# A change to a kernel

A Trainium2 kernel in raw Bass. Each change is traced through the code before it is run; then its result is given, and at the end why.

## The inputs

From the reference program:

~~~python
kernel_name = 'mk_macaron_d1_jaxref_r4_a3cb0b'
~~~

The reference program's inputs, by name, type and shape:

~~~text
L0_attn_x: float32 [2, 2048, 256]
L0_attn_Wq: float32 [256, 256]
L0_attn_bq: float32 [256]
L0_attn_Wk: float32 [256, 1024]
L0_attn_bk: float32 [1024]
L0_attn_Wv: float32 [256, 1024]
L0_attn_bv: float32 [1024]
L0_attn_Wo: float32 [1024, 256]
L0_attn_bo: float32 [256]
L0_attn_Wc: float32 [16, 64]
L0_ffn_W_r: float32 [256, 256]
L0_ffn_W_k: float32 [256, 256]
L0_ffn_W_v: float32 [256, 256]
L0_ffn_mu_r: float32 [256]
L0_ffn_mu_k: float32 [256]
~~~

## The kernel

This version passes the check below. Parts that the changes do not touch are left out, as marked.

~~~python
import concourse.bass as bass
from concourse import mybir
from contextlib import ExitStack
def macaron_block(nc, x, out, ffn_wr, ffn_wk, ffn_wv, mu_r, mu_k, wq, bq, wk_t, bk, wc_t, wv, bv, wo, bo,
                  qk_scratch, shift_scratch, den_scratch, rden_scratch):
    fp32, bf16, i32 = mybir.dt.float32, mybir.dt.bfloat16, mybir.dt.int32
    ALU, ACT, AX = mybir.AluOpType, mybir.ActivationFunctionType, mybir.AxisListType
    P = 128
    C = wq.shape[2]
    BATCH = qk_scratch.shape[0]
    T = x.shape[0] // BATCH
    KT = C // P
    CH = 512
    NCH = T // CH
    BPC = CH // P
    NBLK = T // P
    HEADS, LAT = 16, 64
    HD = C // HEADS
    PAIRS = HEADS // 2
    SLOTS = 6
    QROWS = SLOTS * HD + 1
    SCALE = LAT ** -0.5
    EPS = 1e-5
    SAFE = 35.0 / SCALE
    MARGIN = 1.01
    MASKED = -3.0e38
    UNITS = []
# ... lines 28 to 30 left out
    NU = len(UNITS)
    FIRST = [u for u in range(NU) if u == 0 or UNITS[u - 1][0] != UNITS[u][0]]
    LAST = [u for u in range(NU) if u == NU - 1 or UNITS[u + 1][0] != UNITS[u][0]]
    DIAG = [sum(UNITS[v][3] for v in range(u)) for u in range(NU)]
    NDIAG = NCH * BPC
    NP_BUF = 4
    PV_LAG = 3
    GROUPS = NCH // 2
    assert NU % NP_BUF == 0 and NU % 2 == 0
    ctx = ExitStack()
    with ctx:
        def sb(name, shape, dt=fp32):
            return ctx.enter_context(nc.sbuf_tensor(name, shape, dt))
        def sem(name):
            return ctx.enter_context(nc.semaphore(name))
# ... lines 46 to 57 left out
        tri = sb("tri", [P, P])
# ... lines 59 to 64 left out
        flag = sb("flag", [1, 1], i32)
        qs = [sb(f"qs{i}", [P, 2, T], bf16) for i in range(2)]
        ks = [sb(f"ks{i}", [P, 2, T], bf16) for i in range(2)]
        vb = [sb(f"vb{i}", [P, NBLK, P]) for i in range(2)]
        probs = [sb(f"probs{i}", [P, 2, CH]) for i in range(NP_BUF)]
# ... lines 70 to 73 left out
        def view(t, k, n, shape):
            flat = t[:].rearrange("p a b -> p (a b)")[:, 2 * k:2 * (k + n)].bitcast(fp32)
            return flat.rearrange("p (a b) -> p a b", a=shape[0])
        W = CH * KT
# ... lines 78 to 95 left out
        pa, pb, pc, pd = (ctx.enter_context(nc.psum_tensor(n, [P, 2, CH], fp32)) for n in ("pa", "pb", "pc", "pd"))
        scores = [pa, pb]
        banks = [t[:, i, :] for t in (pa, pb, pc, pd) for i in range(2)]
# ... lines 99 to 101 left out
        out_stored = [sem(f"out_stored{c}") for c in range(NCH)]
# ... lines 103 to 105 left out
        xnt_made, xnt_copied = sem("xnt_made"), sem("xnt_copied")
        mixed = sem("mixed")
        gate_made, gate_ready = sem("gate_made"), sem("gate_ready")
        k_made, k_relu, kact_ready = sem("k_made"), sem("k_relu"), sem("kact_ready")
        ffn_made, ffn_read, ffn_added = sem("ffn_made"), sem("ffn_read"), sem("ffn_added")
# ... lines 111 to 113 left out
        q_saved, k_saved = sem("q_saved"), sem("k_saved")
# ... lines 115 to 117 left out
        over_ready, over_counted, flag_ready = sem("over_ready"), sem("over_counted"), sem("flag_ready")
        pair_loaded = [sem(f"pair_loaded{i}") for i in range(2)]
# ... lines 120 to 122 left out
        den_sent, den_back, rden_made, rden_sent, rden_back = (
            sem("den_sent"), sem("den_back"), sem("rden_made"), sem("rden_sent"), sem("rden_back"))
        y_scaled, bo_added, o_made, o_added = sem("y_scaled"), sem("bo_added"), sem("o_made"), sem("o_added")
        g_loaded, g_scored, g_read, g_max, g_sent = (
            sem("g_loaded"), sem("g_scored"), sem("g_read"), sem("g_max"), sem("g_sent"))
        LN_TURNS, FFN_TURNS, VT = 3 * NCH, 2 * NCH, BPC * 2
        def ln(b, st, c):
            return b * LN_TURNS + (st * NCH + c)
        def ff(b, w, c):
            return b * FFN_TURNS + (w * NCH + c)
        def wait_alone(eng, s, count):
            eng.wait_ge(s, count)
            eng.sem_inc(waited, 1)
        block = ctx.enter_context(nc.Block())
        @block.sync
        def _(sp):
            sp.dma_start(wk_raw, wk_t).then_inc(wk_loaded, 16)
            sp.dma_start(b_k_raw[:], bk).then_inc(wk_loaded, 16)
            sp.wait_ge(wc_zeroed, 1)
            for i in range(2):
                sp.dma_start(wc_pair[i * LAT:(i + 1) * LAT, i * HD:(i + 1) * HD], wc_t).then_inc(wc_loaded, 16)
            for dst, src in ((w_r, ffn_wr), (w_k, ffn_wk), (w_v, ffn_wv), (mur, mu_r), (muk, mu_k), (w_q, wq),
                             (b_q, bq), (w_val, wv), (w_o, wo)):
                sp.dma_start(dst[:], src).then_inc(w_loaded, 16)
            sp.dma_start(b_val[:], bv.to_broadcast([P, HEADS * LAT])).then_inc(w_loaded, 16)
            sp.dma_start(b_o[:], bo.to_broadcast([P, C])).then_inc(w_loaded, 16)
            def load_pair(b, p, par):
                def head_rows_of(what, part):
                    src = qk_scratch[b, what, part, bass.ds(p * (2 * HD), 2 * HD), :]
                    return src.rearrange("(h d) t -> d h t", h=2)
                for s, (qp, kp) in enumerate(((0, 0), (0, 1), (0, 2), (1, 0), (1, 1), (2, 0))):
                    sp.dma_start(qs[par][s * HD:(s + 1) * HD, :, :], head_rows_of(0, qp)).then_inc(pair_loaded[par], 16)
                    sp.dma_start(ks[par][s * HD:(s + 1) * HD, :, :], head_rows_of(1, kp)).then_inc(pair_loaded[par], 16)
                src = shift_scratch[b, bass.ds(p * 2, 2), :].rearrange("(o h) t -> o h t", o=1)
                sp.dma_start(qs[par][QROWS - 1:QROWS, :, :], src).then_inc(pair_loaded[par], 16)
                sp.dma_start(vb[par][:].rearrange("p a b -> p (a b)"),
                             slots[:, bass.ds(p, 1), :].rearrange("p o n -> p (o n)")).then_inc(pair_loaded[par], 16)
            def reciprocals(n):
                for g in range(GROUPS):
                    sp.wait_ge(den_copied, n * GROUPS + (2 + g + 1))
                    sp.dma_start(den_scratch[g], den[0:P:32, g, :]).then_inc(den_sent, 16)
                sp.wait_ge(den_sent, n * (16 * GROUPS) + 16 * GROUPS)
                sp.dma_start(den_c[:], den_scratch.rearrange("g r (a c) -> (g r a) c", c=2 * T // P)).then_inc(den_back, 16)
                sp.wait_ge(rden_made, n + 1)
                sp.dma_start(rden_scratch.rearrange("g r (a c) -> (g r a) c", c=2 * T // P), rden_c[:]).then_inc(rden_sent, 16)
                sp.wait_ge(rden_sent, n * 16 + 16)
                sp.wait_ge(y_scaled, n)
                for h in range(2):
                    src = rden_scratch.rearrange("g (c h) n -> h (g c) n", h=2)[h:h + 1]
                    sp.dma_start(rden[h * LAT:(h + 1) * LAT, :, :],
                                 src.to_broadcast([LAT, NCH, CH])).then_inc(rden_back, 16)
            with sp.Fori(0, BATCH) as b:
                for c in range(NCH):
                    sp.wait_ge(out_stored[c], b * 16)
                    if c == 0:
                        pass
                    rows = x[bass.ds(b * T + c * CH, CH), :].rearrange("(n p) c -> p n c", p=P)
                    sp.dma_start(x_sb[:, c * BPC:(c + 1) * BPC, :], rows).then_inc(x_loaded[c], 16)
                for c in range(NCH):
                    for what, parts, split, saved in ((0, q_parts, q_split, q_saved), (1, k_parts, k_split, k_saved)):
                        sp.wait_ge(split, b * NCH + (c + 1))
                        dst = qk_scratch[b, what, :, :, c * CH:(c + 1) * CH].rearrange("s (f p) t -> p (s f) t", p=P)
                        sp.dma_start(dst, parts.rearrange("p s f t -> p (s f) t")).then_inc(saved, 16)
                sp.wait_ge(shift_ready, b + 1)
                sp.dma_start(shift_scratch[b], shift).then_inc(shift_saved, 16)
                wait_alone(sp, q_saved, b * (16 * NCH) + 16 * NCH)
                wait_alone(sp, k_saved, b * (16 * NCH) + 16 * NCH)
                wait_alone(sp, shift_saved, b * 16 + 16)
                wait_alone(sp, v_stored, b * (NCH * VT) + NCH * VT)
                wait_alone(sp, valued, b * (PAIRS * NU) + NP_BUF)
                for par in range(2):
                    load_pair(b, par, par)
                with sp.Fori(0, PAIRS // 2) as pp:
                    for par in range(2):
# ... lines 197 to 203 left out
                for c in range(NCH):
                    sp.wait_ge(ffn_added, ff(b, 1, c) + 1)
                    rows = out[bass.ds(b * T + c * CH, CH), :].rearrange("(n p) c -> p n c", p=P)
                    sp.dma_start(rows, x_sb[:, c * BPC:(c + 1) * BPC, :]).then_inc(out_stored[c], 16)
            for c in range(NCH):
                sp.wait_ge(out_stored[c], 16 * BATCH)
            sp.wait_ge(rden_back, 32 * PAIRS * BATCH)
        @block.tensor
        def _(pe):
            mm = nc.tensor.matmul
            def transposes(b, st, c):
                pe.wait_ge(xn_ready, ln(b, st, c) + 1)
                pe.wait_ge(xnt_copied, ln(b, st, c))
                if st == 2 and c == 0:
                    pe.wait_ge(o_added, b * NBLK + (NBLK - 6))
                for ft in range(KT):
                    for i in range(BPC):
                        last = nc.tensor.transpose(pa[:, ft, i * P:(i + 1) * P], xn[c % 2][:, i, ft * P:(ft + 1) * P],
                                                   ident[:])
                last.then_inc(xnt_made, 1)
            def ffn(b, w):
                st = 2 * w
                transposes(b, st, 0)
                for c in range(NCH):
                    pe.wait_ge(mixed, ff(b, w, c) + 1)
                    pe.wait_ge(gate_ready, ff(b, w, c))
                    if w == 1 and c == 0:
                        pe.wait_ge(o_added, b * NBLK + (NBLK - 2))
                    for i in range(BPC):
                        for kt in range(KT):
                            last = mm(pc[:, i // 2, (i % 2) * C:(i % 2 + 1) * C], x_r[c % 2][:, kt, i * P:(i + 1) * P],
                                      w_r[:, kt, :], start=kt == 0, stop=kt == KT - 1)
                    last.then_inc(gate_made, 1)
                    pe.wait_ge(k_relu, ff(b, w, c))
                    for mt in range(KT):
                        for kt in range(KT):
                            last = mm(pb[:, mt, :], w_k[:, kt, mt * P:(mt + 1) * P], x_k[c % 2][:, kt, :],
                                      start=kt == 0, stop=kt == KT - 1)
                    last.then_inc(k_made, 1)
                    if c + 1 < NCH:
                        transposes(b, st, c + 1)
                    pe.wait_ge(kact_ready, ff(b, w, c) + 1)
                    pe.wait_ge(ffn_read, ff(b, w, c))
                    if w == 1 and c == 0:
                        pe.wait_ge(o_added, b * NBLK + NBLK)
                    for i in range(BPC):
                        for kt in range(KT):
                            last = mm(pd[:, i // 2, (i % 2) * C:(i % 2 + 1) * C], kact[c % 2][:, kt, i * P:(i + 1) * P],
                                      w_v[:, kt, :], start=kt == 0, stop=kt == KT - 1)
                    last.then_inc(ffn_made, 1)
            def projections(b):
                transposes(b, 1, 0)
                for c in range(NCH):
                    turn = b * NCH + c
                    pe.wait_ge(xnt_copied, ln(b, 1, c) + 1)
                    if c == 0:
                        pe.wait_ge(k_relu, ff(b, 0, NCH - 1) + 1)
                        pe.wait_ge(gate_ready, ff(b, 0, NCH - 1) + 1)
                        pe.wait_ge(ffn_read, ff(b, 0, NCH - 1) + 1)
                    else:
                        pe.wait_ge(norms_read, turn)
                    xt = xnt[c % 2][:, :, 1:CH + 1]
                    for dst, wt, made in ((pb, w_q, q_made), (pc, w_kc, kp_made)):
                        if dst is pc and c > 0:
                            pe.wait_ge(kp_copied, turn)
                        for mt in range(KT):
                            for kt in range(KT):
                                last = mm(dst[:, mt, :], wt[:, kt, mt * P:(mt + 1) * P], xt[:, kt, :],
                                          start=kt == 0, stop=kt == KT - 1)
                        last.then_inc(made, 1)
                    for i in range(VT):
                        if i == VT // 2 and c + 1 < NCH:
                            transposes(b, 1, c + 1)
                        if c > 0 or i > 1:
                            pe.wait_ge(v_stored, turn * VT + (i - 1))
                        blk, half = i // 2, i % 2
                        for kt in range(KT):
                            last = mm(pd[:, i % 2, :], xt[:, kt, blk * P:(blk + 1) * P],
                                      w_val[:, kt, half * CH:(half + 1) * CH], start=kt == 0, stop=kt == KT - 1)
                        last.then_inc(v_made, 1)
                    pe.wait_ge(squares, turn * 2 + 2)
                    for what in range(2):
                        for ft in range(KT):
                            last = mm(pb[0:HEADS, what, :], head_rows[:, ft, :], sq[what][:, ft, :],
                                      start=ft == 0, stop=ft == KT - 1)
                    last.then_inc(norms_made, 1)
                pe.wait_ge(over_ready, b + 1)
                wait_alone(pe, norms_read, (b + 1) * NCH)
                mm(pb[0:1, 0, 0:1], over[:], ones[0:HEADS, 0:1], start=True, stop=True).then_inc(over_counted, 1)
            def score(n, par, u):
                c, j, off, _ = UNITS[u]
                pe.wait_ge(exped, n * NU + (u + 1))
                for h in range(2):
                    last = mm(scores[u % 2][:, h, off:], ks[par][0:QROWS, h, j * P:(j + 1) * P],
                              qs[par][0:QROWS, h, c * CH + off:(c + 1) * CH], start=True, stop=True)
                last.then_inc(scored, 1)
# ... lines 300 to 311 left out
            def denominators(n, g):
                last_unit = LAST[2 * g + 1]
                pe.wait_ge(summed, n * NU + (last_unit + NP_BUF + 1))
                pe.wait_ge(den_copied, n * GROUPS + (g + 1))
                for r in range(4):
                    last = mm(pd[32 * r:32 * (r + 1), g, :], ones[:], acc[2 * g + r // 2][:, r % 2, :],
                              start=True, stop=True)
                last.then_inc(den_made, 1)
# ... lines 320 to 337 left out
            with pe.Fori(0, BATCH) as b:
                ffn(b, 0)
                projections(b)
                wait_alone(pe, ones_rows, b * 2 + 2)
                with pe.Fori(0, PAIRS // 2) as pp:
                    n0 = b * PAIRS + pp * 2
                    for s in range(2 * NU + PV_LAG):
                        if s < 2 * NU:
                            par, u = divmod(s, NU)
                            if u == 0:
                                pe.wait_ge(pair_loaded[par], (b * (PAIRS // 2) + pp) * (16 * 14) + 16 * 14)
                            score(n0 + par, par, u)
                        v = s - PV_LAG
# ... lines 351 to 356 left out
                for half in range(2):
                    for p in range(PAIRS):
                        if half == 0:
                            pe.wait_ge(y_scaled, b * PAIRS + (p + 1))
                        for j in range(8):
                            blk = half * 8 + j
                            if p == 0 and half == 1:
                                pe.wait_ge(o_added, b * NBLK + (j + 1))
                            if p == 0 and half == 0 and j == 0:
                                pe.wait_ge(exped, (b + 1) * (PAIRS * NU) + 2)
                                pe.wait_ge(y_copied, (b + 1) * (PAIRS * NCH) + 2)
                                pe.wait_ge(den_copied, (b + 1) * (PAIRS * GROUPS) + 2)
                            last = mm(banks[j][:, 0:C], slots[:, p, blk * P:(blk + 1) * P], w_o[:, p, :],
                                      start=p == 0, stop=p == PAIRS - 1)
# ... lines 371 to 374 left out
        def _(act):
            A = nc.scalar.activation
            def copy_xnt(b, st, c):
                act.wait_ge(xnt_made, ln(b, st, c) + 1)
                if st != 1:
                    act.wait_ge(mixed, ff(b, st // 2, c))
                elif c < 2:
                    act.wait_ge(mixed, ff(b, 1, 0))
                else:
                    act.wait_ge(v_made, (b * NCH + (c - 1)) * VT)
                A(xnt[c % 2][:, :, 1:CH + 1], pa[:], ACT.Copy).then_inc(xnt_copied, 1)
            def ffn(b, w):
                copy_xnt(b, 2 * w, 0)
                for c in range(NCH):
                    act.wait_ge(gate_made, ff(b, w, c) + 1)
                    if c >= 2:
                        act.wait_ge(ffn_read, ff(b, w, c - 1))
                    A(gate[c % 2].rearrange("p (a b) c -> p a (b c)", a=2), pc[:], ACT.Sigmoid).then_inc(gate_ready, 1)
                    act.wait_ge(k_made, ff(b, w, c) + 1)
                    if c >= 2:
                        act.wait_ge(ffn_made, ff(b, w, c - 1))
                    A(kact[c % 2][:], pb[:], ACT.Relu).then_inc(k_relu, 1)
                    act.wait_ge(k_relu, ff(b, w, c) + 1)
                    A(kact[c % 2][:], kact[c % 2][:], ACT.Square).then_inc(kact_ready, 1)
                    if c + 1 < NCH:
                        copy_xnt(b, 2 * w, c + 1)
            act.sem_inc(exped, 2)
            act.sem_inc(y_copied, 2)
            act.sem_inc(den_copied, 2)
            act.wait_ge(kc_done, 1)
            A(w_kc[:], pa[:, :, 0:C], ACT.Copy).then_inc(kc_copied, 1)
            A(b_kc[:], pb[:, 0, 0:KT], ACT.Copy).then_inc(kc_copied, 1)
            act.wait_ge(w_loaded, 16 * 11)
            act.wait_ge(kc_copied, 2)
            with act.Fori(0, BATCH) as b:
                ffn(b, 0)
                copy_xnt(b, 1, 0)
                for c in range(NCH):
                    turn = b * NCH + c
                    for what, (src, dst, bias, made, copied) in enumerate(((pb, qf, b_q, q_made, q_copied),
                                                                           (pc, kf, b_kc, kp_made, kp_copied))):
                        act.wait_ge(made, turn + 1)
                        if c > 0:
                            act.wait_ge((q_split, k_split)[what], turn)
                        for mt in range(KT):
                            last = A(dst[:, mt, :], src[:, mt, :], ACT.Identity, bias=bias[:, mt:mt + 1])
                        last.then_inc(copied, 1)
                    if c > 0:
                        act.wait_ge(norms_made, turn)
                    for what, (src, copied) in enumerate(((qf, q_copied), (kf, kp_copied))):
                        act.wait_ge(copied, turn + 1)
                        A(sq[what], src, ACT.Square).then_inc(squares, 1)
                    if c + 1 < NCH:
                        copy_xnt(b, 1, c + 1)
                act.wait_ge(bound_inputs, b + 1)
                A(qnorm, qnorm, ACT.Sqrt, scale=kmax[:, 0:1]).then_inc(bound_ready, 1)
                with act.Fori(0, PAIRS // 2) as pp:
                    n0 = b * PAIRS + pp * 2
                    def y_copy(v, c):
                        n, par = n0 + v // NU, v // NU
                        act.wait_ge(valued, n * NU + (LAST[c] + NP_BUF + 1))
                        dst = slots[:, bass.ds(pp * 2 + par, 1), c * CH:(c + 1) * CH].rearrange("p o n -> p (o n)")
                        A(dst, pc[:, c % 2, :], ACT.Copy).then_inc(y_copied, 1)
                    def den_copy(v, g):
                        n = n0 + v // NU
                        act.wait_ge(den_made, n * GROUPS + (g + GROUPS + 1))
                        act.wait_ge(den_sent, n * (16 * GROUPS))
                        A(den[:, g, :], pd[:, g, :], ACT.Copy).then_inc(den_copied, 1)
                    for s in range(2 * NU + 1):
                        if s < 2 * NU:
                            par, u = divmod(s, NU)
                            n, off = n0 + par, UNITS[u][2]
                            act.wait_ge(scored, n * NU + (u + 1))
                            act.wait_ge(valued, n * NU + (u + 1))
                            act.wait_ge(summed, n * NU + (u + 1))
                            A(probs[u % NP_BUF][:, :, off:], scores[u % 2][:, :, off:], ACT.Exp,
                              scale=SCALE).then_inc(exped, 1)
# ... lines 452 to 459 left out
        def _(pool):
            g = nc.gpsimd
            g.memset(wc_pair[:], 0.0).then_inc(wc_zeroed, 1)
            g.memset(ident[:], 0.0).then_inc(pool_step, 1)
            g.memset(ones[:], 1.0).then_inc(consts_set, 1)
            g.memset(eps_half[:], -0.5).then_inc(pool_step, 1)
            g.memset(head_rows[:], 1.0).then_inc(pool_step, 1)
            g.memset(tri[:], 0.0).then_inc(pool_step, 1)
            pool.wait_ge(pool_step, 4)
            g.affine_select(out=ident[:], in_=ident[:], compare_op=ALU.not_equal, fill=1.0, base=0,
                            pattern=[[-1, P]], channel_multiplier=1).then_inc(ident_set, 1)
            g.affine_select(out=tri[:], in_=tri[:], compare_op=ALU.is_ge, fill=MASKED, base=0,
                            pattern=[[-1, P]], channel_multiplier=1).then_inc(consts_set, 1)
            hr = head_rows[:]
            g.affine_select(out=hr, in_=hr, compare_op=ALU.is_ge, fill=0.0, base=0,
                            pattern=[[P, KT], [-HD, HEADS]], channel_multiplier=1).then_inc(pool_step, 1)
            pool.wait_ge(pool_step, 5)
            g.affine_select(out=hr, in_=hr, compare_op=ALU.is_ge, fill=0.0, base=HD - 1,
                            pattern=[[-P, KT], [HD, HEADS]], channel_multiplier=-1).then_inc(consts_set, 1)
            def ln_power(b, st, c):
                turn = ln(b, st, c)
                wait_alone(pool, stats_ready, turn + 1)
                g.tensor_scalar(rstd[:, c % 2, :], mv[:, c % 2, :, 1], EPS, None, ALU.add).then_inc(pool_step, 1)
                pool.wait_ge(pool_step, turn + 6)
                g.tensor_tensor(rstd[:, c % 2, :], rstd[:, c % 2, :], eps_half[:], ALU.pow).then_inc(rstd_ready, 1)
            with pool.Fori(0, BATCH) as b:
                for st in range(2):
                    for c in range(NCH):
                        ln_power(b, st, c)
                pool.wait_ge(xn_ready, ln(b, 1, NCH - 1) + 1)
                pool.wait_ge(w_loaded, 16 * 11)
                for i in range(NBLK):
                    g.tensor_tensor(x_sb[:, i, :], x_sb[:, i, :], b_o[:], ALU.add).then_inc(bo_added, 1)
                def scale_y(n, p):
                    pool.wait_ge(rden_back, n * 32 + 32)
                    pool.wait_ge(y_copied, n * NCH + (NCH + 2))
                    y = slots[:, bass.ds(p, 1), :].rearrange("p o n -> p (o n)")
                    g.tensor_tensor(y, y, rden[:].rearrange("p a b -> p (a b)"), ALU.mult).then_inc(y_scaled, 1)
                with pool.Fori(0, PAIRS // 2) as pp:
                    n0 = b * PAIRS + pp * 2
                    for par in range(2):
                        for u, (c, j, off, diag) in enumerate(UNITS):
                            if diag:
                                wait_alone(pool, exped, (n0 + par) * NU + (u + 3))
                                tile = probs[u % NP_BUF][:, :, off:off + P]
                                g.affine_select(out=tile, in_=tile, compare_op=ALU.is_ge, fill=0.0, base=0,
                                                pattern=[[0, 2], [1, P]], channel_multiplier=-1).then_inc(masked, 1)
                            if u == LAST[2]:
                                if par == 0:
                                    with pool.If(pp > 0):
                                        before = nc.s_assert_within(
                                            pp * 2 - 1, 0, PAIRS - 1,
                                            skip_runtime_bounds_check_because="the first turn is left out")
                                        scale_y(n0 - 1, before)
                                else:
                                    scale_y(n0, pp * 2)
                scale_y(b * PAIRS + (PAIRS - 1), PAIRS - 1)
                for c in range(NCH):
                    ln_power(b, 2, c)
        @block.vector
        def _(dve):
            v = nc.vector
            count = [0]
            def link(b, ins, alone=False):
                count[0] += 1
                ins.then_inc(dve_step, 1)
                (wait_alone if alone else type(dve).wait_ge)(dve, dve_step, b * STEPS + count[0])
            def ln_stats(b, st, c):
                if st == 0:
                    dve.wait_ge(x_loaded[c], b * 16 + 16)
                elif st == 1:
                    dve.wait_ge(ffn_added, ff(b, 0, c) + 1)
                else:
                    dve.wait_ge(o_added, b * NBLK + (c + 1) * BPC)
                for i in range(BPC):
                    last = v.bn_stats(stats[:, c % 2, i, :], x_sb[:, c * BPC + i, :])
                link(b, last, alone=True)
                for i in range(BPC):
                    last = v.bn_aggr(mv[:, c % 2, i, :], stats[:, c % 2, i, :])
                last.then_inc(stats_ready, 1)
            def ln_apply(b, st, c):
                turn = ln(b, st, c)
                dve.wait_ge(rstd_ready, turn + 1)
                if c >= 2:
                    dve.wait_ge(xnt_made, turn - 1)
                elif st > 0:
                    dve.wait_ge(xnt_made, ln(b, st, 0))
                for i in range(BPC):
                    last = v.tensor_scalar(xn[c % 2][:, i, :], x_sb[:, c * BPC + i, :], mv[:, c % 2, i, 0:1],
                                           rstd[:, c % 2, i:i + 1], ALU.subtract, ALU.mult)
                last.then_inc(xn_ready, 1)
            def mix(b, w, c):
                cur, old = xnt[c % 2], xnt[(c + 1) % 2]
                dve.wait_ge(xnt_copied, ln(b, 2 * w, c) + 1)
                if c == 0:
                    link(b, v.memset(cur[:, :, 0:1], 0.0))
                else:
                    link(b, v.tensor_copy(cur[:, :, 0:1], old[:, :, CH:CH + 1]))
                if c >= 2:
                    dve.wait_ge(k_made, ff(b, w, c - 1))
                link(b, v.tensor_tensor(diff, cur[:, :, 1:CH + 1], cur[:, :, 0:CH], ALU.subtract))
                for dst, mu in ((x_r, mur), (x_k, muk)):
                    for kt in range(KT):
                        last = v.scalar_tensor_tensor(dst[c % 2][:, kt, :], diff[:, kt, :], mu[:, kt:kt + 1],
                                                      cur[:, kt, 0:CH], ALU.mult, ALU.add)
                last.then_inc(mixed, 1)
            def add_ffn(b, w, c):
                dve.wait_ge(ffn_made, ff(b, w, c) + 1)
                dve.wait_ge(gate_ready, ff(b, w, c) + 1)
                v.scalar_tensor_tensor(prod, pd[:].rearrange("p a (b c) -> p (a b) c", c=C), 0.5,
                                       gate[c % 2], ALU.mult, ALU.mult).then_inc(ffn_read, 1)
                dve.wait_ge(ffn_read, ff(b, w, c) + 1)
                xc = x_sb[:, c * BPC:(c + 1) * BPC, :]
                ins = v.tensor_tensor(xc, xc, prod, ALU.add)
                ins.then_inc(ffn_added, 1)
            def ffn(b, w):
                st = 2 * w
                ln_stats(b, st, 0)
                ln_apply(b, st, 0)
                for c in range(NCH):
                    if c + 1 < NCH:
                        ln_stats(b, st, c + 1)
                    mix(b, w, c)
                    if c + 1 < NCH:
                        ln_apply(b, st, c + 1)
                    add_ffn(b, w, c)
            dve.wait_ge(w_loaded, 16 * 11)
            dve.wait_ge(consts_set, 3)
            dve.sem_inc(summed, NP_BUF)
            with dve.Fori(0, BATCH) as b:
                ffn(b, 0)
                ln_stats(b, 1, 0)
                ln_apply(b, 1, 0)
                for c in range(NCH):
# ... lines 594 to 597 left out
                    def store_v(i):
                        blk, half = c * BPC + i // 2, i % 2
                        dve.wait_ge(v_made, turn * VT + (i + 1))
                        per = PAIRS // 2
                        dst = slots[:, half * per:(half + 1) * per, blk * P:(blk + 1) * P]
                        v.tensor_tensor(dst, pd[:, i % 2, :].rearrange("p (a b) -> p a b", a=per),
                                        b_val[:, half * CH:(half + 1) * CH].rearrange("p (a b) -> p a b", a=per),
                                        ALU.add).then_inc(v_stored, 1)
                    for what, (src, parts, copied, saved, split) in enumerate((
                            (qf, q_parts, q_copied, q_saved, q_split), (kf, k_parts, kp_copied, k_saved, k_split))):
                        store_v(4 * what)
                        dve.wait_ge(copied, turn + 1)
                        dve.wait_ge(saved, turn * 16)
                        link(b, v.tensor_copy(parts[:, 0], src))
                        store_v(4 * what + 1)
                        link(b, v.tensor_tensor(rest[what][:], src, parts[:, 0], ALU.subtract))
                        store_v(4 * what + 2)
                        link(b, v.tensor_copy(parts[:, 1], rest[what][:]))
                        store_v(4 * what + 3)
                        v.tensor_tensor(parts[:, 2], rest[what][:], parts[:, 1], ALU.subtract).then_inc(split, 1)
                    dve.wait_ge(norms_made, turn + 1)
                    v.tensor_copy(qnorm[:, c * CH:(c + 1) * CH], pb[0:HEADS, 0, :])
                    v.tensor_reduce(kmax4[:, c:c + 1], pb[0:HEADS, 1, :], AX.X, ALU.max).then_inc(norms_read, 1)
                dve.wait_ge(norms_read, (b + 1) * NCH)
                v.tensor_reduce(kmax[:], kmax4[:], AX.X, ALU.max).then_inc(bound_inputs, 1)
                dve.wait_ge(bound_ready, b + 1)
                v.tensor_scalar(shift, qnorm, -MARGIN, None, ALU.mult).then_inc(shift_ready, 1)
                link(b, v.tensor_reduce(kmax4[:, 0:1], qnorm, AX.X, ALU.max))
                v.tensor_scalar(over[:], kmax4[:, 0:1], SAFE, None, ALU.is_gt).then_inc(over_ready, 1)
                dve.wait_ge(over_counted, b + 1)
                v.tensor_copy(flag[:], pb[0:1, 0, 0:1]).then_inc(flag_ready, 1)
                dve.wait_ge(k_saved, b * (16 * NCH) + 16 * NCH)
                dve.wait_ge(q_saved, b * (16 * NCH) + 16 * NCH)
                for i in range(2):
                    v.memset(ks[i][QROWS - 1:QROWS, :, :], 1.0).then_inc(ones_rows, 1)
                def invert(n):
                    dve.wait_ge(den_back, n * 16 + 16)
                    v.reciprocal(rden_c[:], den_c[:]).then_inc(rden_made, 1)
                with dve.Fori(0, PAIRS // 2) as pp:
                    n0 = b * PAIRS + pp * 2
                    for par in range(2):
                        n = n0 + par
                        for u, (c, j, off, diag) in enumerate(UNITS):
# ... lines 641 to 644 left out
                            if u in FIRST:
                                dve.wait_ge(den_made, n * GROUPS + (c // 2 + 1))
                                v.tensor_copy(acc[c][:], probs[u % NP_BUF][:]).then_inc(summed, 1)
                            else:
                                dve.wait_ge(summed, n * NU + (u + NP_BUF))
                                a = acc[c][:, :, off:]
                                v.tensor_tensor(a, a, probs[u % NP_BUF][:, :, off:], ALU.add).then_inc(summed, 1)
                            if u == 16:
                                if par == 0:
# ... lines 654 to 665 left out
STEPS = 53
_IN = ["x", "ffn_wr", "ffn_wk", "ffn_wv", "mu_r", "mu_k", "wq", "bq", "wk_t", "bk", "wc_t", "wv", "bv", "wo", "bo"]
# ... lines 668 to 670 left out
    def rows(w, n=128):
        return np.ascontiguousarray(w.reshape(-1, n, w.shape[-1]).transpose(1, 0, 2))
    def cols(v, n=128):
        return np.ascontiguousarray(v.reshape(-1, n).T)
# ... lines 675 to 683 left out
def kernel(**inputs):
# ... lines 685 to 691 left out
    ins = [nc.dram_tensor(f"in_{k}", arrays[f"in_{k}"].shape, mybir.dt.from_np(arrays[f"in_{k}"].dtype),
                          kind="ExternalInput").ap() for k in _IN]
    out = nc.dram_tensor("out", (batch * t, c), mybir.dt.float32, kind="ExternalOutput").ap()
    qk = nc.dram_tensor("qk_scratch", (batch, 2, 3, c, t), mybir.dt.bfloat16, kind="Internal").ap()
    shift = nc.dram_tensor("shift_scratch", (batch, heads, t), mybir.dt.bfloat16, kind="Internal").ap()
    den = nc.dram_tensor("den_scratch", (2, 4, 512), mybir.dt.float32, kind="Internal").ap()
    rden = nc.dram_tensor("rden_scratch", (2, 4, 512), mybir.dt.float32, kind="Internal").ap()
# ... lines 699 to 702 left out
~~~

## The check

Each version is built for the chip and then run in the instruction-level simulator with its race detector on. The run must end, and the outputs must be finite and agree with the reference within bounds. A version can fail by a data race, a semaphore race, a deadlock, NaN or inf, wrong values, a read of memory that it has not written, or a refusal by the build. The simulator fills memory that was never written with NaN and refuses most reads of bytes that still belong to an earlier tile.

## Change 1, to the kernel above

~~~diff
--- before.py
+++ after.py
@@ -17,8 +17,8 @@
     HEADS, LAT = 16, 64
     HD = C // HEADS
     PAIRS = HEADS // 2
-    SLOTS = 6
-    QROWS = SLOTS * HD + 1
+    PRODUCTS = ((0, 0), (0, 1), (0, 2), (1, 0), (1, 1), (2, 0))
+    QROWS = len(PRODUCTS) * HD + 1
     SCALE = LAT ** -0.5
     EPS = 1e-5
     SAFE = 35.0 / SCALE
@@ -123,8 +123,8 @@
         den_sent, den_back, rden_made, rden_sent, rden_back = (
             sem("den_sent"), sem("den_back"), sem("rden_made"), sem("rden_sent"), sem("rden_back"))
         y_scaled, bo_added, o_made, o_added = sem("y_scaled"), sem("bo_added"), sem("o_made"), sem("o_added")
-        g_loaded, g_scored, g_read, g_max, g_sent = (
-            sem("g_loaded"), sem("g_scored"), sem("g_read"), sem("g_max"), sem("g_sent"))
+        g_loaded, g_scored, g_read, g_max, g_sent, g_step = (
+            sem("g_loaded"), sem("g_scored"), sem("g_read"), sem("g_max"), sem("g_sent"), sem("g_step"))
         LN_TURNS, FFN_TURNS, VT = 3 * NCH, 2 * NCH, BPC * 2
         def ln(b, st, c):
             return b * LN_TURNS + (st * NCH + c)
@@ -133,9 +133,18 @@
         def wait_alone(eng, s, count):
             eng.wait_ge(s, count)
             eng.sem_inc(waited, 1)
+        G_TURNS, G_STEPS = 2 * NBLK, 4
+        g_part = sb("g_part", [P, NCH + 1])
+        g_diag = probs[0][:, 0, 0:P]
+        g_top = sb("g_top", [P, 1])
+        g_shift = sb("g_shift", [P, 2, NBLK], bf16)
+        def g_turn(b, p, i):
+            return (b * PAIRS + p) * G_TURNS + i
         block = ctx.enter_context(nc.Block())
         @block.sync
         def _(sp):
+            for s in (q_saved, k_saved, den_sent, g_sent, *out_stored):
+                sp.sem_inc(s, 16)
             sp.dma_start(wk_raw, wk_t).then_inc(wk_loaded, 16)
             sp.dma_start(b_k_raw[:], bk).then_inc(wk_loaded, 16)
             sp.wait_ge(wc_zeroed, 1)
@@ -146,13 +155,14 @@
                 sp.dma_start(dst[:], src).then_inc(w_loaded, 16)
             sp.dma_start(b_val[:], bv.to_broadcast([P, HEADS * LAT])).then_inc(w_loaded, 16)
             sp.dma_start(b_o[:], bo.to_broadcast([P, C])).then_inc(w_loaded, 16)
+            def part_rows(b, p, what, part):
+                src = qk_scratch[b, what, part, bass.ds(p * (2 * HD), 2 * HD), :]
+                return src.rearrange("(h d) t -> d h t", h=2)
             def load_pair(b, p, par):
-                def head_rows_of(what, part):
-                    src = qk_scratch[b, what, part, bass.ds(p * (2 * HD), 2 * HD), :]
-                    return src.rearrange("(h d) t -> d h t", h=2)
-                for s, (qp, kp) in enumerate(((0, 0), (0, 1), (0, 2), (1, 0), (1, 1), (2, 0))):
-                    sp.dma_start(qs[par][s * HD:(s + 1) * HD, :, :], head_rows_of(0, qp)).then_inc(pair_loaded[par], 16)
-                    sp.dma_start(ks[par][s * HD:(s + 1) * HD, :, :], head_rows_of(1, kp)).then_inc(pair_loaded[par], 16)
+                for s, (qp, kp) in enumerate(PRODUCTS):
+                    rows = slice(s * HD, (s + 1) * HD)
+                    sp.dma_start(qs[par][rows, :, :], part_rows(b, p, 0, qp)).then_inc(pair_loaded[par], 16)
+                    sp.dma_start(ks[par][rows, :, :], part_rows(b, p, 1, kp)).then_inc(pair_loaded[par], 16)
                 src = shift_scratch[b, bass.ds(p * 2, 2), :].rearrange("(o h) t -> o h t", o=1)
                 sp.dma_start(qs[par][QROWS - 1:QROWS, :, :], src).then_inc(pair_loaded[par], 16)
                 sp.dma_start(vb[par][:].rearrange("p a b -> p (a b)"),
@@ -161,19 +171,19 @@
                 for g in range(GROUPS):
                     sp.wait_ge(den_copied, n * GROUPS + (2 + g + 1))
                     sp.dma_start(den_scratch[g], den[0:P:32, g, :]).then_inc(den_sent, 16)
-                sp.wait_ge(den_sent, n * (16 * GROUPS) + 16 * GROUPS)
+                sp.wait_ge(den_sent, n * (16 * GROUPS) + 16 * GROUPS + 16)
                 sp.dma_start(den_c[:], den_scratch.rearrange("g r (a c) -> (g r a) c", c=2 * T // P)).then_inc(den_back, 16)
                 sp.wait_ge(rden_made, n + 1)
                 sp.dma_start(rden_scratch.rearrange("g r (a c) -> (g r a) c", c=2 * T // P), rden_c[:]).then_inc(rden_sent, 16)
                 sp.wait_ge(rden_sent, n * 16 + 16)
-                sp.wait_ge(y_scaled, n)
+                sp.wait_ge(y_scaled, n + 1)
                 for h in range(2):
                     src = rden_scratch.rearrange("g (c h) n -> h (g c) n", h=2)[h:h + 1]
                     sp.dma_start(rden[h * LAT:(h + 1) * LAT, :, :],
                                  src.to_broadcast([LAT, NCH, CH])).then_inc(rden_back, 16)
             with sp.Fori(0, BATCH) as b:
                 for c in range(NCH):
-                    sp.wait_ge(out_stored[c], b * 16)
+                    sp.wait_ge(out_stored[c], b * 16 + 16)
                     if c == 0:
                         pass
                     rows = x[bass.ds(b * T + c * CH, CH), :].rearrange("(n p) c -> p n c", p=P)
@@ -185,11 +195,27 @@
                         sp.dma_start(dst, parts.rearrange("p s f t -> p (s f) t")).then_inc(saved, 16)
                 sp.wait_ge(shift_ready, b + 1)
                 sp.dma_start(shift_scratch[b], shift).then_inc(shift_saved, 16)
-                wait_alone(sp, q_saved, b * (16 * NCH) + 16 * NCH)
-                wait_alone(sp, k_saved, b * (16 * NCH) + 16 * NCH)
+                wait_alone(sp, q_saved, b * (16 * NCH) + 16 * NCH + 16)
+                wait_alone(sp, k_saved, b * (16 * NCH) + 16 * NCH + 16)
                 wait_alone(sp, shift_saved, b * 16 + 16)
                 wait_alone(sp, v_stored, b * (NCH * VT) + NCH * VT)
                 wait_alone(sp, valued, b * (PAIRS * NU) + NP_BUF)
+                wait_alone(sp, flag_ready, b + 1)
+                general = sp.value_load(flag[0:1, 0:1], min_val=0, max_val=HEADS)
+                with sp.If(general > 0):
+                    with sp.Fori(0, PAIRS) as p:
+                        for s, (qp, kp) in enumerate(PRODUCTS):
+                            rows = slice(s * HD, (s + 1) * HD)
+                            sp.dma_start(qs[0][rows, :, :], part_rows(b, p, 0, qp)).then_inc(g_loaded, 16)
+                            sp.dma_start(ks[0][rows, :, :], part_rows(b, p, 1, kp)).then_inc(g_loaded, 16)
+                        sp.wait_ge(g_max, b * PAIRS + p + 1)
+                        dst = shift_scratch[b, bass.ds(p * 2, 2), :].rearrange("h (n p) -> p h n", p=P)
+                        with nc.allow_non_contiguous_dma(reason="a column of maxima becomes a row"):
+                            sp.dma_start(dst, g_shift[:]).then_inc(g_sent, 16)
+                        wait_alone(sp, g_sent, (b * PAIRS + p) * 16 + 32)
+                with sp.Else():
+                    sp.sem_inc(g_loaded, PAIRS * len(PRODUCTS) * 32)
+                    sp.sem_inc(g_sent, PAIRS * 16)
                 for par in range(2):
                     load_pair(b, par, par)
                 with sp.Fori(0, PAIRS // 2) as pp:
@@ -206,14 +232,14 @@
                     rows = out[bass.ds(b * T + c * CH, CH), :].rearrange("(n p) c -> p n c", p=P)
                     sp.dma_start(rows, x_sb[:, c * BPC:(c + 1) * BPC, :]).then_inc(out_stored[c], 16)
             for c in range(NCH):
-                sp.wait_ge(out_stored[c], 16 * BATCH)
+                sp.wait_ge(out_stored[c], 16 * BATCH + 16)
             sp.wait_ge(rden_back, 32 * PAIRS * BATCH)
         @block.tensor
         def _(pe):
             mm = nc.tensor.matmul
             def transposes(b, st, c):
                 pe.wait_ge(xn_ready, ln(b, st, c) + 1)
-                pe.wait_ge(xnt_copied, ln(b, st, c))
+                pe.wait_ge(xnt_copied, ln(b, st, c) + 1)
                 if st == 2 and c == 0:
                     pe.wait_ge(o_added, b * NBLK + (NBLK - 6))
                 for ft in range(KT):
@@ -225,8 +251,8 @@
                 st = 2 * w
                 transposes(b, st, 0)
                 for c in range(NCH):
-                    pe.wait_ge(mixed, ff(b, w, c) + 1)
-                    pe.wait_ge(gate_ready, ff(b, w, c))
+                    pe.wait_ge(mixed, ff(b, w, c) + 1 + 1)
+                    pe.wait_ge(gate_ready, ff(b, w, c) + 1)
                     if w == 1 and c == 0:
                         pe.wait_ge(o_added, b * NBLK + (NBLK - 2))
                     for i in range(BPC):
@@ -234,7 +260,7 @@
                             last = mm(pc[:, i // 2, (i % 2) * C:(i % 2 + 1) * C], x_r[c % 2][:, kt, i * P:(i + 1) * P],
                                       w_r[:, kt, :], start=kt == 0, stop=kt == KT - 1)
                     last.then_inc(gate_made, 1)
-                    pe.wait_ge(k_relu, ff(b, w, c))
+                    pe.wait_ge(k_relu, ff(b, w, c) + 1)
                     for mt in range(KT):
                         for kt in range(KT):
                             last = mm(pb[:, mt, :], w_k[:, kt, mt * P:(mt + 1) * P], x_k[c % 2][:, kt, :],
@@ -243,7 +269,7 @@
                     if c + 1 < NCH:
                         transposes(b, st, c + 1)
                     pe.wait_ge(kact_ready, ff(b, w, c) + 1)
-                    pe.wait_ge(ffn_read, ff(b, w, c))
+                    pe.wait_ge(ffn_read, ff(b, w, c) + 1)
                     if w == 1 and c == 0:
                         pe.wait_ge(o_added, b * NBLK + NBLK)
                     for i in range(BPC):
@@ -255,11 +281,11 @@
                 transposes(b, 1, 0)
                 for c in range(NCH):
                     turn = b * NCH + c
-                    pe.wait_ge(xnt_copied, ln(b, 1, c) + 1)
+                    pe.wait_ge(xnt_copied, ln(b, 1, c) + 1 + 1)
                     if c == 0:
-                        pe.wait_ge(k_relu, ff(b, 0, NCH - 1) + 1)
-                        pe.wait_ge(gate_ready, ff(b, 0, NCH - 1) + 1)
-                        pe.wait_ge(ffn_read, ff(b, 0, NCH - 1) + 1)
+                        pe.wait_ge(k_relu, ff(b, 0, NCH - 1) + 1 + 1)
+                        pe.wait_ge(gate_ready, ff(b, 0, NCH - 1) + 1 + 1)
+                        pe.wait_ge(ffn_read, ff(b, 0, NCH - 1) + 1 + 1)
                     else:
                         pe.wait_ge(norms_read, turn)
                     xt = xnt[c % 2][:, :, 1:CH + 1]
@@ -338,6 +364,23 @@
             with pe.Fori(0, BATCH) as b:
                 ffn(b, 0)
                 projections(b)
+                wait_alone(pe, flag_ready, b + 1)
+                general = pe.value_load(flag[0:1, 0:1], min_val=0, max_val=HEADS)
+                with pe.If(general > 0):
+                    with pe.Fori(0, PAIRS) as p:
+                        loads = len(PRODUCTS) * 32
+                        wait_alone(pe, g_loaded, (b * PAIRS + p) * loads + loads)
+                        for i in range(G_TURNS):
+                            h, blk = divmod(i, NBLK)
+                            pe.wait_ge(g_read, g_turn(b, p, i) + 1)
+                            for k in range(blk // BPC + 1):
+                                width = min(CH, (blk + 1) * P - k * CH)
+                                last = mm(banks[k][:, 0:width], qs[0][0:QROWS - 1, h, blk * P:(blk + 1) * P],
+                                          ks[0][0:QROWS - 1, h, k * CH:k * CH + width], start=True, stop=True)
+                            last.then_inc(g_scored, 1)
+                        wait_alone(pe, g_read, g_turn(b, p, G_TURNS) + 1)
+                with pe.Else():
+                    pe.sem_inc(g_scored, PAIRS * G_TURNS)
                 wait_alone(pe, ones_rows, b * 2 + 2)
                 with pe.Fori(0, PAIRS // 2) as pp:
                     n0 = b * PAIRS + pp * 2
@@ -357,7 +400,7 @@
                 for half in range(2):
                     for p in range(PAIRS):
                         if half == 0:
-                            pe.wait_ge(y_scaled, b * PAIRS + (p + 1))
+                            pe.wait_ge(y_scaled, b * PAIRS + (p + 1) + 1)
                         for j in range(8):
                             blk = half * 8 + j
                             if p == 0 and half == 1:
@@ -377,9 +420,9 @@
             def copy_xnt(b, st, c):
                 act.wait_ge(xnt_made, ln(b, st, c) + 1)
                 if st != 1:
-                    act.wait_ge(mixed, ff(b, st // 2, c))
+                    act.wait_ge(mixed, ff(b, st // 2, c) + 1)
                 elif c < 2:
-                    act.wait_ge(mixed, ff(b, 1, 0))
+                    act.wait_ge(mixed, ff(b, 1, 0) + 1)
                 else:
                     act.wait_ge(v_made, (b * NCH + (c - 1)) * VT)
                 A(xnt[c % 2][:, :, 1:CH + 1], pa[:], ACT.Copy).then_inc(xnt_copied, 1)
@@ -388,16 +431,18 @@
                 for c in range(NCH):
                     act.wait_ge(gate_made, ff(b, w, c) + 1)
                     if c >= 2:
-                        act.wait_ge(ffn_read, ff(b, w, c - 1))
+                        act.wait_ge(ffn_read, ff(b, w, c - 1) + 1)
                     A(gate[c % 2].rearrange("p (a b) c -> p a (b c)", a=2), pc[:], ACT.Sigmoid).then_inc(gate_ready, 1)
                     act.wait_ge(k_made, ff(b, w, c) + 1)
                     if c >= 2:
                         act.wait_ge(ffn_made, ff(b, w, c - 1))
                     A(kact[c % 2][:], pb[:], ACT.Relu).then_inc(k_relu, 1)
-                    act.wait_ge(k_relu, ff(b, w, c) + 1)
+                    act.wait_ge(k_relu, ff(b, w, c) + 1 + 1)
                     A(kact[c % 2][:], kact[c % 2][:], ACT.Square).then_inc(kact_ready, 1)
                     if c + 1 < NCH:
                         copy_xnt(b, 2 * w, c + 1)
+            for s in (xnt_copied, gate_ready, k_relu):
+                act.sem_inc(s, 1)
             act.sem_inc(exped, 2)
             act.sem_inc(y_copied, 2)
             act.sem_inc(den_copied, 2)
@@ -438,7 +483,7 @@
                     def den_copy(v, g):
                         n = n0 + v // NU
                         act.wait_ge(den_made, n * GROUPS + (g + GROUPS + 1))
-                        act.wait_ge(den_sent, n * (16 * GROUPS))
+                        act.wait_ge(den_sent, n * (16 * GROUPS) + 16)
                         A(den[:, g, :], pd[:, g, :], ACT.Copy).then_inc(den_copied, 1)
                     for s in range(2 * NU + 1):
                         if s < 2 * NU:
@@ -460,6 +505,7 @@
         def _(pool):
             g = nc.gpsimd
             g.memset(wc_pair[:], 0.0).then_inc(wc_zeroed, 1)
+            pool.sem_inc(y_scaled, 1)
             g.memset(ident[:], 0.0).then_inc(pool_step, 1)
             g.memset(ones[:], 1.0).then_inc(consts_set, 1)
             g.memset(eps_half[:], -0.5).then_inc(pool_step, 1)
@@ -550,7 +596,7 @@
                 last.then_inc(xn_ready, 1)
             def mix(b, w, c):
                 cur, old = xnt[c % 2], xnt[(c + 1) % 2]
-                dve.wait_ge(xnt_copied, ln(b, 2 * w, c) + 1)
+                dve.wait_ge(xnt_copied, ln(b, 2 * w, c) + 1 + 1)
                 if c == 0:
                     link(b, v.memset(cur[:, :, 0:1], 0.0))
                 else:
@@ -565,10 +611,10 @@
                 last.then_inc(mixed, 1)
             def add_ffn(b, w, c):
                 dve.wait_ge(ffn_made, ff(b, w, c) + 1)
-                dve.wait_ge(gate_ready, ff(b, w, c) + 1)
+                dve.wait_ge(gate_ready, ff(b, w, c) + 1 + 1)
                 v.scalar_tensor_tensor(prod, pd[:].rearrange("p a (b c) -> p (a b) c", c=C), 0.5,
                                        gate[c % 2], ALU.mult, ALU.mult).then_inc(ffn_read, 1)
-                dve.wait_ge(ffn_read, ff(b, w, c) + 1)
+                dve.wait_ge(ffn_read, ff(b, w, c) + 1 + 1)
                 xc = x_sb[:, c * BPC:(c + 1) * BPC, :]
                 ins = v.tensor_tensor(xc, xc, prod, ALU.add)
                 ins.then_inc(ffn_added, 1)
@@ -586,6 +632,8 @@
             dve.wait_ge(w_loaded, 16 * 11)
             dve.wait_ge(consts_set, 3)
             dve.sem_inc(summed, NP_BUF)
+            for s in (ffn_read, mixed, g_read):
+                dve.sem_inc(s, 1)
             with dve.Fori(0, BATCH) as b:
                 ffn(b, 0)
                 ln_stats(b, 1, 0)
@@ -607,7 +655,7 @@
                             (qf, q_parts, q_copied, q_saved, q_split), (kf, k_parts, kp_copied, k_saved, k_split))):
                         store_v(4 * what)
                         dve.wait_ge(copied, turn + 1)
-                        dve.wait_ge(saved, turn * 16)
+                        dve.wait_ge(saved, turn * 16 + 16)
                         link(b, v.tensor_copy(parts[:, 0], src))
                         store_v(4 * what + 1)
                         link(b, v.tensor_tensor(rest[what][:], src, parts[:, 0], ALU.subtract))
@@ -626,10 +674,39 @@
                 v.tensor_scalar(over[:], kmax4[:, 0:1], SAFE, None, ALU.is_gt).then_inc(over_ready, 1)
                 dve.wait_ge(over_counted, b + 1)
                 v.tensor_copy(flag[:], pb[0:1, 0, 0:1]).then_inc(flag_ready, 1)
-                dve.wait_ge(k_saved, b * (16 * NCH) + 16 * NCH)
-                dve.wait_ge(q_saved, b * (16 * NCH) + 16 * NCH)
+                dve.wait_ge(k_saved, b * (16 * NCH) + 16 * NCH + 16)
+                dve.wait_ge(q_saved, b * (16 * NCH) + 16 * NCH + 16)
                 for i in range(2):
                     v.memset(ks[i][QROWS - 1:QROWS, :, :], 1.0).then_inc(ones_rows, 1)
+                wait_alone(dve, flag_ready, b + 1)
+                general = dve.value_load(flag[0:1, 0:1], min_val=0, max_val=HEADS)
+                with dve.If(general > 0):
+                    with dve.Fori(0, PAIRS) as p:
+                        wait_alone(dve, g_sent, (b * PAIRS + p) * 16 + 16)
+                        for i in range(G_TURNS):
+                            h, blk = divmod(i, NBLK)
+                            k, low = blk // BPC, blk % BPC * P
+                            turn = g_turn(b, p, i)
+                            def g_link(ins, step):
+                                ins.then_inc(g_step, 1)
+                                dve.wait_ge(g_step, turn * G_STEPS + step)
+                            g_link(v.memset(g_part[:], MASKED), 1)
+                            dve.wait_ge(g_scored, turn + 1)
+                            for full in range(k):
+                                v.tensor_reduce(g_part[:, full:full + 1], banks[full][:], AX.X, ALU.max)
+                            if low:
+                                v.tensor_reduce(g_part[:, k:k + 1], banks[k][:, 0:low], AX.X, ALU.max)
+                            g_link(v.tensor_tensor(g_diag, banks[k][:, low:low + P], tri[:], ALU.add), 2)
+                            g_link(v.tensor_reduce(g_part[:, NCH:NCH + 1], g_diag, AX.X, ALU.max), 3)
+                            g_link(v.tensor_reduce(g_top[:], g_part[:], AX.X, ALU.max), 4)
+                            last = v.tensor_scalar(g_shift[:, h, blk:blk + 1], g_top[:], -1.0, None, ALU.mult)
+                            last.then_inc(g_read, 1)
+                        dve.wait_ge(g_read, g_turn(b, p, G_TURNS) + 1)
+                        dve.sem_inc(g_max, 1)
+                with dve.Else():
+                    dve.sem_inc(g_step, PAIRS * G_TURNS * G_STEPS)
+                    dve.sem_inc(g_read, PAIRS * G_TURNS)
+                    dve.sem_inc(g_max, PAIRS)
                 def invert(n):
                     dve.wait_ge(den_back, n * 16 + 16)
                     v.reciprocal(rden_c[:], den_c[:]).then_inc(rden_made, 1)
~~~

### Trace

1. Hunks in order.
 - `SLOTS` becomes `PRODUCTS`, six tuples, with `QROWS` rederived.
 - New semaphore `g_step`. New tiles `g_part`, `g_top`, `g_shift`; alias `g_diag` on `probs[0]`; helper `g_turn`.
 - SP raises `q_saved`, `k_saved`, `den_sent`, `g_sent`, `out_stored[c]` by 16 at the start, and their waits move up.
 - `load_pair` is refactored onto `part_rows`.
 - `y_scaled` waits gain 1, and Pool raises it once.
 - SP, PE and DVE gain `flag_ready` waits, `value_load` of `flag`, and If/Else branches using `qs[0]`, `ks[0]`, PSUM banks 0 to 3, `shift_scratch` and the `g_*` semaphores.
 - ACT raises `xnt_copied`, `gate_ready`, `k_relu` by 1; DVE raises `ffn_read`, `mixed`, `g_read` by 1; their waits gain 1.

2. Refactor. Six products give `QROWS` = 6*HD+1. The product order equals the old literal and `part_rows` has the old body, so `load_pair` still issues 6*2+2 = 14 DMAs, matching PE's `16 * 14`. The inner `rows` slice is local to `load_pair`. In the general branch `rows` is reassigned before use, and the later `rows = out[...]` is also assigned before use. Nothing changes in the data.

3. ACT biases. Is any wait on `xnt_copied` left at the old count? `transposes` waits ln+1, `projections` ln+2, `mix` ln+2. At ln=0 PE's first transpose waits 1, met by `act.sem_inc(s, 1)`. ACT's first copy needs `xnt_made`, raised after that transpose, so only the bias can meet it. At c=1 PE waits 2, which needs the first copy. The last trip of stage 2, ln=11, needs 12, i.e. 11 copies. Consistent.

4. `gate_ready`: PE ffn +1, projections +2, `add_ffn` +2. `k_relu`: PE +1, projections +2, ACT before Square +2. That last one matters: Square reads what Relu wrote, and at turn 0 it waits 2, so the bias alone does not satisfy it. All moved.

5. DVE biases. `ffn_read`: PE ffn +1, projections +2, ACT `ff(b, w, c - 1) + 1`, DVE's own read of `prod` +2. `mixed`: PE ffn +2, all `copy_xnt` arms that use it +1. Can ACT or PE stall on 1 for ever at the start? DVE raises them after `w_loaded` and `consts_set`, which SP and Pool supply without needing these semaphores. No cycle follows.

6. `y_scaled`: `reciprocals` n+1, PE `(p + 1) + 1`. Pool raises 1 at the start, then each `scale_y(n)` makes the count n+2. At n=0 SP waits 1, met by the bias, and `scale_y(0)` needs `rden_back` from that same SP sequence, so the +1 cannot come from anywhere else. PE's last pair needs 9 in batch 0: 1 + 8. Agreed.

7. SP biases. `den_sent` at n=0: two DMAs give 16+32 = 48, and SP waits 32+16 = 48. `den_copy` at n=1 waits 32+16 = 48, both DMAs of n=0; at n=0 it waits 16, the bias. `q_saved`: DVE at turn 1 waits 32, and turn 1's DMA needs the `split` raised later, so only turn 0's DMA can supply it. The final waits are 64+16 = 80 on both SP and DVE. `out_stored`: 16 at b=0, end 16*BATCH+16. SP issues its own increments first, before any DMA on these semaphores, so a DMA's increment does not stand in for the bias.

8. Left-out lines (300-311, 320-337, 197-203, 351-356, 594-597, 654-665, _layout, kernel) could hold further waits on these semaphores; they are not guessed at.

9. The flag. DVE writes `flag` and raises `flag_ready`; SP, PE and DVE each wait b+1 before `value_load`. Could this deadlock? `flag_ready` needs `over_counted` from PE's `projections`, which precedes PE's wait, and `bound_ready` from ACT. SP's waits before it depend on `v_stored` and on its own DMAs. DVE waits `k_saved` and `q_saved`, DMAs that SP issued earlier. No ring. The next batch's write of `flag` follows SP's next x loads and PE's next `over_counted`, both after the reads.

10. Do both branches leave equal counts? With NBLK=16, `G_TURNS` = 32.
 - `g_loaded`: 8*12*16 = 1536, Else 8*6*32 = 1536.
 - `g_sent`: 8*16 = 128 both ways.
 - `g_scored`: 256 and 256.
 - `g_step`: 32*8*4 = 1024 and 1024.
 - `g_read`: 256 and 256; `g_max`: 8 and 8.
 All equal. In the Else branch nobody waits on them in that batch. The Trainium skill does not give a bound on one increment of 1536.

11. General branch, p=0. SP loads 12 slices and PE waits 192*16/16 = 192, i.e. `loads`. i=0: `g_read` >= 1, the bias; blk=0, width 128, bank 0. DVE waits `g_scored` 1, masks with `tri`, adds into `g_diag`, reduces. i=15: k=0..3, widths 512,512,512,min(512,2048-1536)=512; DVE takes three full banks, low=384, then columns 384:512. i=16 begins head 1 and waits `g_read` 17. The end waits 33, and `g_max` becomes 1, which SP awaits. No bank is rewritten before DVE's last read of it.

12. Are DVE read-after-writes covered? The VectorE page says the pipeline drain does not make a same-engine read-after-write safe. The memset is followed by a wait, the `g_diag` add by a wait, the diagonal reduce by a wait, the total by a wait at step 4. The partial reductions precede the add in the FIFO that its increment ends, and two waits pass before `g_part` is read. Unwritten columns hold MASKED, so no NaN enters.

13. `g_shift` is rewritten for p=1 only after `g_sent` >= 32, SP's store landed. `qs[0]` is reloaded after `g_max` and that store. `shift_scratch` was saved before (`shift_saved`) and is read by `load_pair` after the wait for 32. Row QROWS-1 of `ks[0]`, memset by DVE, is disjoint from rows 0:QROWS-1. `probs[0]` is taken after `g_scored`, behind PE's earlier uses.

14. Legality and old PSUM users. `tensor_tensor` has one PSUM input and SBUF `tri`, allowed by the PSUM page; matmul widths are at most 512 fp32, one bank. Banks 0 to 3 are `pa` and `pb`: the last `pa` copy and `norms_read` were awaited, and `pb[0:1]` is read before `flag_ready`. New bytes per partition are 20+4+64; the total cannot be formed.

15. Weighing: every printed wait on a raised semaphore moved with it, both branches balance, and the new dependencies form no ring. The riskiest new access is the general loads into `qs[0]`, closed by the `q_saved`, `k_saved`, `shift_saved`, `flag_ready` waits. Remaining doubt lies in left-out waits, space and builder acceptance of the branch. The forecast is a pass.

Verdict before the run: it passes the check (chance of passing: 82 in 100).

### Result

The version passed the check.

## Why change 1 passed

A near version failed with a data race:

~~~text
RaceCondition: Single-core race (core 0)
READ(flag) without proper synchronization with prior op WRITE(flag) which is DVE instruction #205, but this READ is only synchronized with DVE instructions through #204.
Prior Instruction I-4240 : DVE TensorCopy wait:S[over_counted]>=R[DVE_tmp_4226] out=[dt.int32@flag_set:[[1, 1], [1, 1]]] in=[dt.float32@pb_set:[[1024, 1], [1, 1]]]  update:S[flag_ready]++1
Current Instruction I-4250 : DVE TensorLoad out=[R[DVE_tmp_load_flag_4249]] in=[dt.int32@flag_set:[[1, 1], [1, 1]]] 
~~~

From that version to this one:

~~~diff
--- before.py
+++ after.py
@@ -679,4 +679,5 @@
                 for i in range(2):
                     v.memset(ks[i][QROWS - 1:QROWS, :, :], 1.0).then_inc(ones_rows, 1)
+                wait_alone(dve, flag_ready, b + 1)
                 general = dve.value_load(flag[0:1, 0:1], min_val=0, max_val=HEADS)
                 with dve.If(general > 0):
~~~

The easiest place to break is the vector engine's load of a flag that it has itself just written. `v.tensor_copy(flag[:], pb[0:1, 0, 0:1]).then_inc(flag_ready, 1)` stores the flag, and a few lines later `dve.value_load(flag[0:1, 0:1], ...)` takes it into a register for `dve.If(general > 0)`. Both stand in one engine's program, so the wait can look unnecessary.

The near version lacked exactly `wait_alone(dve, flag_ready, b + 1)`. Its message names the pair: the TensorLoad I-4250 reads `flag`, the TensorCopy I-4240 is DVE instruction #205, and the read is synchronized only through #204. The lines between do not close that: `k_saved` and `q_saved` count SP's stores, and the two `ks` memsets raise `ones_rows`, which DVE does not await there.

The added wait asks for b+1, the count that batch b's copy raises, so the load follows the completed write. SP and PE carry the same wait before their loads.

The rule comes from the message: program order on DVE does not order this load after the write. The Trainium skill's VectorE page agrees in kind, stating that the pipeline drain does not make a same-engine read-after-write safe. What a chip would read without the wait was not run.

The trace in hindsight. The forecast was right. Step 9 decided it: it records that SP, PE and DVE each wait b+1 before `value_load`. It then tests that wait only for deadlock, without saying why DVE needs one after its own write, and the last step ranks the loads into `qs[0]` as the riskiest access instead.

One step is false. Step 9 says "SP's waits before it depend on `v_stored` and on its own DMAs"; SP also waits on `split`, `shift_ready` and `valued`, among others. DVE raises the first two before `flag_ready`, so the conclusion stands for them; where `valued` gets its first `NP_BUF` is not printed.

Step 8 sets aside left-out waits, and step 14 leaves the space total open. The result settles build and space, and the waits that the simulated run executed; which side of the branch it took is not printed.

To carry over. When a change loads a value into a register to branch on it, check that every loading engine, the one that wrote the value included, is first ordered after the completed write, for example by a wait on the semaphore that the write itself raises.
